# A change to a kernel

A Trainium2 kernel in raw Bass. Each change is traced through the code before it is run; then its result is given, and at the end why.

## The inputs

From the reference program:

~~~python
kernel_name = 'mk_prb_d1_jaxref_r8_5d4ddb'
_drawn_inputs = setup_inputs
def setup_inputs(seed: int=0):
    np.random.seed(seed)
    _w = jnp.asarray
    def _L0_attn_setup():
        import jax, jax.numpy as jnp
        import numpy as np
        B, S, D = (2, 256, 128)
        H, DH = (16, 64)
        SCALE = DH ** (-0.5)
        key = jax.random.key(seed)
        ks = jax.random.split(key, 5)
        def w(k, shape):
            return jax.random.normal(k, shape, dtype=jnp.float32) * 0.02
        return {'x': jax.random.normal(ks[0], (B, S, D), dtype=jnp.float32), 'Wq': w(ks[1], (D, H * DH)), 'Wk': w(ks[2], (D, H * DH)), 'Wv': w(ks[3], (D, H * DH)), 'Wo': w(ks[4], (H * DH, D)), 'bo': jnp.zeros((D,), dtype=jnp.float32)}
    _L0_attn_in = _L0_attn_setup()
    def _L0_ffn_setup():
        import jax, jax.numpy as jnp
        import numpy as np
        B, T, D, E = (4, 128, 128, 8)
        HD = 4 * D
        key = jax.random.key(seed)
        k1, k2, k3, k4 = jax.random.split(key, 4)
        std = 0.5 * D ** (-0.5)
        bound = 3.0 ** 0.5 * std
        x = jax.random.normal(k1, (B, T, D), dtype=jnp.float32)
        router_w = jax.random.normal(k2, (E, D), dtype=jnp.float32) * 0.02
        expert_fc = jax.random.uniform(k3, (E, D, HD), dtype=jnp.float32, minval=-bound, maxval=bound)
        expert_proj = jax.random.normal(k4, (E, D, HD), dtype=jnp.float32) * 0.02
        return {'x': x, 'router_w': router_w, 'expert_fc': expert_fc, 'expert_proj': expert_proj}
    _L0_ffn_in = _L0_ffn_setup()
    _d = {'L0_attn_x': _L0_attn_in['x'], 'L0_attn_Wq': _L0_attn_in['Wq'], 'L0_attn_Wk': _L0_attn_in['Wk'], 'L0_attn_Wv': _L0_attn_in['Wv'], 'L0_attn_Wo': _L0_attn_in['Wo'], 'L0_attn_bo': _L0_attn_in['bo'], 'L0_ffn_router_w': _L0_ffn_in['router_w'], 'L0_ffn_expert_fc': _L0_ffn_in['expert_fc'], 'L0_ffn_expert_proj': _L0_ffn_in['expert_proj']}
    _x0 = _d['L0_attn_x']
    _d['L0_attn_x'] = jax.random.normal(jax.random.fold_in(jax.random.key(seed), 1), (1, 2048, 128), dtype=_x0.dtype)
    del _x0
    return _d
def setup_inputs(seed=0):
    import zlib
    import numpy as np
    out = dict(_drawn_inputs(seed))
    spreads = {'L0_attn_bo': (0.0, 0.316)}
    factors = {'L0_attn_Wq': 8.0, 'L0_attn_Wk': 8.0, 'L0_attn_Wv': 8.0, 'L0_attn_Wo': 8.0}
    for name, (base, spread) in spreads.items():
        noise = np.random.default_rng([zlib.crc32(name.encode()), seed]).standard_normal(out[name].shape)
        drawn = base * np.exp(spread * noise) if base else spread * noise
        out[name] = jnp.asarray(drawn.astype(out[name].dtype))
    for name, factor in factors.items():
        out[name] = (out[name] * factor).astype(out[name].dtype)
    return out
~~~

## The kernel

This version passes the check below. Parts that the changes do not touch are left out, as marked.

~~~python
from contextlib import ExitStack
import numpy as np
import concourse.bass as bass
from concourse import mybir
F32 = mybir.dt.float32
F32R = mybir.dt.float32r
U32 = mybir.dt.uint32
I32 = mybir.dt.int32
ALU = mybir.AluOpType
ACT = mybir.ActivationFunctionType
AX = mybir.AxisListType
S, D, H, DH = 2048, 128, 16, 64
E, HD = 8, 512
P = 128
NT = S // P
QB = 512
JB = S // QB
TB = QB // P
PAIRS = H // 2
NB = PAIRS * JB
NC = HD // P
SCALE = DH ** -0.5
EPS = 1e-5
class Lin:
    def __init__(self, off, coef=0, i=None):
        self.off, self.coef, self.i = off, (coef if i is not None else 0), i
    def __add__(self, k):
        return Lin(self.off + k, self.coef, self.i)
    def __sub__(self, k):
        return self + (-k)
    def __floordiv__(self, k):
        assert self.coef % k == 0
        return Lin(self.off // k, self.coef // k, self.i)
    def __mod__(self, k):
        assert self.coef % k == 0
        return self.off % k
    def place(self, a, r=0):
        v = a * self.off + r
        return v if self.i is None else self.i * (a * self.coef) + v
    def times(self, a, r=0):
        assert self.i is None or a * self.off + r >= 1
        return self.place(a, r)
def wait(eng, sem, value):
    if isinstance(value, int) and value <= 0:
        return
    eng.wait_ge(sem, value)
def address(eng, value):
    return value if isinstance(value, int) else eng.snap(value)
SQ = 32
LEAD = 8
UNITS = 2 * TB * JB
QS = 2
AT_Q, AT_WO, AT_ON = 12, 13, 6
AT_V, AT_K, AT_LOW = (1, 2, 6, 8), (1, 6), 5
# ... lines 55 to 61 left out
def layer(nc, x, wq, wk, wv, wo, bo, router_wT, fc, projT, out):
    with ExitStack() as ctx:
        def sb(name, shape, dt=F32):
            return ctx.enter_context(nc.sbuf_tensor(name, shape, dt))
        def sem(name):
            return ctx.enter_context(nc.semaphore(name))
        def bank(name, n=1):
            return ctx.enter_context(nc.psum_tensor(name, [P, n * QB], F32))
        Y = sb("Y", [P, NT, D])
        xT, xhi, xlo = sb("xT", [P, S]), sb("xhi", [P, S], F32R), sb("xlo", [P, S], F32R)
        ident, ones = sb("ident", [P, P]), sb("ones", [P, P])
        own = [slice(0, DH), slice(DH, P)]
        other = [slice(DH, P), slice(0, DH)]
        maxrow = [slice(DH, DH + 1), slice(0, 1)]
        K1, K2 = ([[sb(f"{n}_{k}{h}", [P, S], F32R) for h in range(2)] for k in range(2)] for n in ("K1", "K2"))
        Q1, Q2 = ([[sb(f"{n}_{k}{h}", [P, QB], F32R) for h in range(2)] for k in range(QS)] for n in ("Q1", "Q2"))
        V = sb("V", [P, NT, P])
        high, low = (sb(n, [P, QB], F32R) for n in ("high", "low"))
# ... lines 80 to 82 left out
        wo_s = [sb(f"wo{k}", [P, D]) for k in range(2)]
        EX = [[sb(f"ex{h}{k}", [P, QB]) for k in range(NT)] for h in range(2)]
# ... lines 85 to 90 stand in the diff
        bob, eps = sb("bob", [P, D]), sb("eps", [P, 1])
        rw = sb("rw", [P, E])
# ... lines 93 to 106 left out
        sorted_x = nc.dram_tensor("sorted_x", (TILES * P, D), F32, kind="Internal").ap()
        sorted_y = nc.dram_tensor("sorted_y", (TILES * P, D), F32, kind="Internal").ap()
        osb, rd = sb("osb", [P, QB]), sb("rd", [P, QB])
        turned = rd
# ... lines 111 to 118 left out
        MB, SB = ([a[:, k * QB:(k + 1) * QB] for k in range(3)] for a in (MB_all, SB_all))
        OB, XB = bank("OB"), bank("XB")
        t_s, t_m, t_pv, t_q, t_k, t_v, t_den, t_wo = (
            sem(f"t_{n}") for n in ("s", "m", "pv", "q", "k", "v", "den", "wo"))
        a_e, a_o, a_q, a_k, a_w, a_v = (
            [sem("a_e0"), sem("a_e1")], *(sem(f"a_{n}") for n in ("o", "q", "k", "w", "v")))
        v_m, v_nm, v_mrow, v_q, v_k, v_w, v_rd, v_y = (
            sem(f"v_{n}") for n in ("m", "nm", "mrow", "q", "k", "w", "rd", "y"))
        sums = [[sem(f"sum{h}_{k}") for k in range(2)] for h in range(2)]
        g_on, g_k0, a_k0 = sem("g_on"), sem("g_k0"), sem("a_k0")
        d_one = [sem(f"d_one{k}") for k in range(2)]
        d_x, d_c = [sem(f"d_x{j}") for j in range(JB)], sem("d_c")
        v_half, v_mv, a_std, v_rs, v_xn, t_x, a_x, g_lo, g_y, g_i, g_z = (sem(n_) for n_ in (
            "v_half", "v_mv", "a_std", "v_rs", "v_xn", "t_x", "a_x", "g_lo", "g_y", "g_i", "g_z"))
        t_lg, t_rk, v_r, v_mask, v_slot, v_own = (
            sem(n_) for n_ in ("t_lg", "t_rk", "v_r", "v_mask", "v_slot", "v_own"))
        d_sort = [sem(f"d_sort{k}") for k in range(2)]
        d_tile, d_tok, v_tok, t_up, t_down, a_up, a_res, g_hid, d_res, d_back, v_back = (
            sem(n_) for n_ in ("d_tile", "d_tok", "v_tok", "t_up", "t_down", "a_up", "a_res", "g_hid", "d_res",
                               "d_back", "v_back"))
# ... lines 139 to 145 stand in the diff
        d_out, d_xn, d_xb, g_back = sem("d_out"), sem("d_xn"), sem("d_xb"), sem("g_back")
        TD = P // SQ * 16
        QD, KD, MD = 6 * 16, 6 * 16, 2 * 16
        def units(n, kt, h):
            g = 2 * kt + h
            if n.off == NB - 1:
# ... lines 152 to 160 left out
        def ring_before(n, i):
            return (n, i - 3) if i >= 3 else (n - 1, i - 3 + UNITS)
# ... lines 163 to 169 stand in the diff
        def batches(kt):
            return {4: [(0, 4)], 8: [(4, 4)], 12: [(8, 4)], NT - 1: [(12, 3)]}.get(kt, [])
        def added(n, kt):
# ... lines 173 to 179 stand in the diff
            return []
        def schedule(eng, first, block, last):
            first()
            block(Lin(0))
            for n in range(1, NB):
                block(Lin(n))
            last()
        def before(n, limit):
# ... lines 188 to 197 stand in the diff
        FIRST_S = 3
        LAST = [SB[0:2], MB[0:2]]
# ... lines 200 to 217 left out
        def chunk(a, j):
            return a[:, j * TB:(j + 1) * TB, :]
        def over(a, n):
# ... lines 221 to 226 stand in the diff
            @block.sync
            def _(sp):
                def load_w(pair):
                    k, cols = pair % 2, bass.ds(address(sp, pair.place(P)), P)
                    wait(sp, t_v, pair.times(JB, -JB))
                    for n, w in enumerate((wq, wk, wv)):
                        sp.dma_start(wraw[k][:, n, :], w[:, cols]).then_inc(d_w[k], 16)
                def load_wo(pair):
                    rows = bass.ds(address(sp, pair.place(P)), P)
                    if pair.i is not None or pair.off:
                        wait(sp, t_wo, pair.times(JB, 1 - JB))
                    sp.dma_start(wo_s[pair % 2][:, :], wo[rows, :]).then_inc(d_wo[pair % 2], 16)
                def copy(dst, src, s):
# ... lines 240 to 246 stand in the diff
                        copy(Q2[k][h][own[h], :], high[own[h], :], d_q[k])
                        copy(Q1[k][h][other[h], :], low[own[h], :], d_q[k])
                def spread_k(pair, c):
                    k, q = pair % 2, slice(c * QB, (c + 1) * QB)
                    wait(sp, v_k, pair.times(JB, c + 1 - JB))
                    for h in range(2):
                        copy(K1[k][h][own[h], q], high[own[h], :], d_k[k])
                        copy(K1[k][h][other[h], q], high[own[h], :], d_k[k])
                        copy(K2[k][h][own[h], q], low[own[h], :], d_k[k])
                def spread_k0(c):
                    q = slice(c * QB, (c + 1) * QB)
                    sp.wait_ge(a_k0, c + 1)
                    for h in range(2):
                        copy(K1[0][h][other[h], q], K1[0][h][own[h], q], d_k0[c])
                def spread_q0():
# ... lines 262 to 270 stand in the diff
                def place_max(m):
                    k = m % QS
                    wait(sp, v_mrow, m.times(1, 1))
                    wait(sp, g_z, 4 + 2 * QS if m.off else 4)
                    for h in range(2):
                        copy(Q2[k][h][maxrow[h], :], mrow[h * TB:(h + 1) * TB, :], d_nm[k])
# ... lines 277 to 280 left out
                def spread_rd(n):
                    wait(sp, d_row, n.times(16, 16))
                    for h in range(2):
                        sp.dma_start(rd[own[h], :], rows_rd[h:h + 1, :].to_broadcast([DH, QB])).then_inc(d_rd, 16)
                def load_tokens(r):
                    wait(sp, v_tok, r.times(1))
                    rows = sorted_x[bass.ds(r.place(P), P), :].rearrange("(i a) d -> a i d", a=SQ)
                    for j in range(P // SQ):
                        sp.dma_start(tok[j * SQ:(j + 1) * SQ, :].rearrange("a (i b) -> a i b", b=SQ),
                                     rows[:, :, j * SQ:(j + 1) * SQ]).then_inc(d_tok, 16)
# ... lines 291 to 308 left out
                def first():
                    xv = x.rearrange("o (t p) d -> p (o t) d", p=P)
                    for j in range(JB):
                        sp.dma_start(chunk(Y, j), chunk(xv, j)).then_inc(d_x[j], 16)
                    load_w(Lin(0))
                    sp.dma_start(rw[:, :], router_wT).then_inc(d_c, 16)
                    sp.dma_start(bob[:, :], bo.rearrange("(o d) -> o d", o=1).to_broadcast([P, D])).then_inc(d_c, 16)
# ... lines 316 to 337 stand in the diff
                    place_ones(1)
                def one(n):
                    pair = n // JB
                    if n % JB == 1 and n.off < NB - 2 * JB:
                        load_w(pair + 2)
                    if n.off == 0:
                        sp.dma_start(sorted_x.rearrange("(r p) d -> p r d", p=P), under(res[:, :], TILES)).then_inc(d_res, 16)
# ... lines 345 to 375 left out
                def last():
                    ov = out.rearrange("o (t p) d -> p (o t) d", p=P)
                    for j in range(JB - 1):
                        sp.wait_ge(v_y, NB - JB + j + 1)
                        sp.wait_ge(g_back, j + 1)
                        sp.dma_start(chunk(ov, j), chunk(Y, j)).then_inc(d_out, 16)
                    for q in range(TB):
                        k = NT - TB + q
                        sp.wait_ge(v_y, NB + q)
                        sp.dma_start(ov[:, k:k + 1, :], Y[:, k:k + 1, :]).then_inc(d_out, 16)
                    sp.wait_ge(d_out, 16 * (JB - 1 + TB))
                schedule(sp, first, one, last)
            @block.gpsimd
            def _(pool):
                def add(n, kt, h):
# ... lines 391 to 397 left out
                    pool.tensor_tensor(a[:, :], src[:, :], EX[h][kt][:, :], ALU.add).then_inc(done, 1)
                def normalise(n):
                    wait(pool, d_rd, n.times(32, 32))
                    wait(pool, a_o, n.times(1, 1))
                    pool.tensor_tensor(on[:, :], osb[:, :], rd[:, :], ALU.mult).then_inc(g_on, 1)
                def square(r):
                    wait(pool, a_up, r.times(1, 1))
                    pool.tensor_tensor(hid[:, :], up[:, :], up[:, :], ALU.mult).then_inc(g_hid, 1)
                def indexed(k):
                    return bass.IndirectOffsetOnAxis(ap=slot[:, k:k + 1], axis=0)
                def low_x(j):
                    q = slice(j * QB, (j + 1) * QB)
                    pool.wait_ge(a_x, j + 1)
                    pool.tensor_tensor(xlo[:, q], xT[:, q], xhi[:, q], ALU.subtract).then_inc(g_lo, 1)
                def low_k0(c):
                    q = slice(c * QB, (c + 1) * QB)
# ... lines 414 to 419 stand in the diff
                    for k in ks:
                        pool.wait_ge(d_xb, 32 * (k // (2 * TB) + 1))
                        pool.indirect_dma_start(sorted_x, indexed(k), to_sort[k // TB % 2][:, k % TB, :], None).then_inc(d_sort[2 * k // NT], 16)
# ... lines 423 to 427 left out
                def first():
# ... lines 429 to 442 left out
                    for a, n, step, base in ((falling, E, -1, E), (tokens_in, NT, P, 0), (tile_no, TILES, 1, 0)):
                        ins = pool.iota(a[:, :], [[step, n]], base=base, channel_multiplier=0,
                                        allow_small_or_imprecise_dtypes=True)
                    ins.then_inc(g_i, 1)
                    pool.wait_ge(g_i, 6)
                    k_zeros, q_zeros = ([t[h][other[h], :] for t in ts for h in range(2)] for ts in (K2, Q2))
                    def zero(z):
                        pool.memset(z.bitcast(F32), 0.0).then_inc(g_z, 1)
                    for z in k_zeros[:2] + q_zeros[:2]:
# ... lines 452 to 476 stand in the diff
                    for kt in range(1, NT):
                        if kt == AT_ON and not (n.i is None and n.off == 0):
# ... lines 479 to 481 left out
                        if on_pool(n, kt):
                            add(n, kt, 0)
                        add(n, kt, 1)
                        if (n.off, kt) in SORT:
# ... lines 486 to 491 stand in the diff
                    for j in range(JB - 1):
                        pool.tensor_tensor(chunk(Y, j), chunk(Y, j), chunk(back, j), ALU.add).then_inc(g_back, 1)
                schedule(pool, first, one, last)
            @block.scalar
            def _(act):
                def exps(n, kt):
                    for h in range(2):
                        wait(act, t_s, n.times(2 * NT, 2 * kt + h + 1))
                        if n.off:
                            wait(act, t_pv, (n - 1).times(NT, NT))
                            wait(act, sums[h][(n - 1) % 2], added(n - 1, kt))
                        elif kt < JB and h == 1:
                            act.wait_ge(d_xn, 16 * JB)
                        act.activation(EX[h][kt][:, :], SB[bank_of(n, 2 * kt + h)][:, :], ACT.Exp).then_inc(a_e[h], 1)
                def split_w(pair):
                    k = pair % 2
                    wait(act, d_w[k], (pair // 2).times(48, 48))
                    wait(act, t_q, pair.times(JB, -JB))
# ... lines 510 to 518 stand in the diff
                    if kind == "k":
                        wait(act, t_k, pair.times(JB, c + 1))
                        staging_free(act, "k", pair, c)
                        act.activation(high[:, :], XB[:, :], ACT.Copy).then_inc(a_k, 1)
                    else:
                        wait(act, t_v, pair.times(JB, c + 1))
                        wait(act, t_pv, pair.times(NT * JB))
                        act.activation(V[:, c * TB:(c + 1) * TB, :].rearrange("p t d -> p (t d)"),
                                       (START_Q if pair.off + c == 0 else XB)[:, :], ACT.Copy).then_inc(a_v, 1)
                def take_o(n):
                    wait(act, t_pv, n.times(NT, NT))
                    act.activation(osb[:, :], OB[:, :], ACT.Copy).then_inc(a_o, 1)
                def root(j):
                    c = slice(j * TB, (j + 1) * TB)
                    act.wait_ge(v_mv, j + 1)
                    act.activation(std[:, c], mean_var[:, c, 1:2].rearrange("p t o -> p (t o)"), ACT.Sqrt,
                                   bias=eps[:, 0:1]).then_inc(a_std, 1)
                def turned(j):
                    q = slice(j * QB, (j + 1) * QB)
                    act.wait_ge(t_x, j + 1)
                    act.activation(xhi[:, q], TX[j][:, :], ACT.Copy)
                    act.activation(xT[:, q], TX[j][:, :], ACT.Copy).then_inc(a_x, 1)
                def high_k0(c):
                    act.wait_ge(t_k, c + 1)
                    for h in range(2):
                        ins = act.activation(K1[0][h][own[h], c * QB:(c + 1) * QB], START[c][own[h], :], ACT.Copy)
                    ins.then_inc(a_k0, 1)
                def copy_k0(c):
                    act.activation(EX[0][c][:, :], START[c][:, :], ACT.Copy).then_inc(a_k, 1)
                def high_q0():
                    act.wait_ge(t_q, 1)
# ... lines 550 to 555 stand in the diff
                def take_result(r):
                    wait(act, t_down, r.times(1, 1))
                    wait(act, d_res, r.times(16, 16))
                    act.activation(res[:, :], XB[:, 0:D], ACT.Copy).then_inc(a_res, 1)
                def first():
                    act.wait_ge(g_i, 2)
# ... lines 562 to 582 stand in the diff
                            elif kind == "q":
                                high_q(Lin(c))
# ... lines 585 to 602 left out
            def _(dve):
                def maxima(m, i, u=None):
                    u = i if u is None else u
                    wait(dve, t_m, m.times(UNITS, i + 1))
                    dve.tensor_reduce(mx[:, m % 2, u:u + 1], MB[bank_of(m, i)][:, :], AX.X, ALU.max).then_inc(v_m, 1)
# ... lines 608 to 618 left out
                def turn_max(m):
# ... lines 620 to 623 left out
                    for j in range(P // SQ):
                        squares = slice(j * SQ, (j + 1) * SQ)
                        ins = dve.transpose(mrow[:, squares].bitcast(F32), nm[squares, :].bitcast(F32))
                    ins.then_inc(v_mrow, 1)
                def add(n, kt):
# ... lines 629 to 635 left out
                    dve.tensor_tensor(a[:, :], src[:, :], EX[0][kt][:, :], ALU.add).then_inc(sums[0][n % 2], 1)
# ... lines 637 to 639 left out
                def low_w(pair):
                    k = pair % 2
                    wait(dve, a_w, pair.times(1, 1))
                    dve.tensor_tensor(wlo[k][:, :, :], wraw[k][:, 0:2, :], whi[k][:, :, :], ALU.subtract).then_inc(v_w, 1)
                def statistics(j):
                    tiles = range(j * TB, (j + 1) * TB)
                    dve.wait_ge(d_x[j], 16)
                    for k in tiles:
                        ins = dve.bn_stats(halves[:, k, :], Y[:, k, :])
                    ins.then_inc(v_half, 1)
                    dve.wait_ge(v_half, j + 1)
# ... lines 651 to 671 stand in the diff
                    ins.then_inc(v_r, 1)
                    dve.wait_ge(v_r, routed[0])
                def choose():
# ... lines 675 to 682 left out
                    dve.tensor_tensor(mask[:, :, :], pick[:, :, :], under(top[:, :], E), ALU.is_equal).then_inc(v_mask, 1)
# ... lines 684 to 721 left out
                def take_back():
                    dve.wait_ge(d_back, 16 * NT)
                    dve.wait_ge(v_y, NB - 2)
                    dve.tensor_tensor(chunk(Y, JB - 1), chunk(Y, JB - 1), chunk(back, JB - 1), ALU.add).then_inc(v_back, 1)
                def low_q(m):
                    wait(dve, a_q, m.times(1, 1))
                    dve.scalar_tensor_tensor(out=low[:, :], in0=XB[:, :], scalar=SCALE, in1=high[:, :],
                                             op0=ALU.mult, op1=ALU.subtract).then_inc(v_q, 1)
                def low_k(pair, c):
                    wait(dve, a_k, pair.times(JB, c + 1))
                    dve.tensor_tensor(low[:, :], XB[:, :], high[:, :], ALU.subtract).then_inc(v_k, 1)
                def fold_sums(n, h):
# ... lines 734 to 738 left out
                    dve.transpose(turned[:, :], acc[h][n % 2][:, :]).then_inc(v_turn, 1)
                    wait(dve, v_turn, n.times(2, h + 1))
                    dve.tensor_reduce(part[:, h * QB // SQ:(h + 1) * QB // SQ], turned[:, :].rearrange("p (t k) -> p t k", k=SQ),
                                      AX.X, ALU.add).then_inc(v_part, 1)
                def sum_parts(n, step):
                    if step in (1, 2):
                        wait(dve, v_part, n.times(2, 2))
                        for j in (2 * step - 2, 2 * step - 1):
                            ins = dve.transpose(parts[:, j * SQ:(j + 1) * SQ], part[j * SQ:(j + 1) * SQ, :])
                        ins.then_inc(v_parts, 1)
                    if step == 3:
                        wait(dve, v_parts, n.times(2, 2))
                        dve.tensor_reduce(den[:, :], parts[:, :].rearrange("t (j b) -> t b j", j=P // SQ), AX.X, ALU.add)                           .then_inc(v_den, 1)
                    if step == 4:
                        wait(dve, v_den, n.times(1, 1))
                        wait(dve, d_row, n.times(16))
# ... lines 755 to 777 stand in the diff
                    minus_max(Lin(0))
                    turn_max(Lin(0))
                    choose()
                    for u in range(MIDDLE):
                        maxima(Lin(1), u)
                    for part in range(3):
                        rank(part)
                def one(n):
                    for kt in range(NT):
# ... lines 787 to 789 left out
                        if 0 < n.off < NB - 1:
                            late = n.off - 1 in LATE
                            if late and kt == 1:
                                fold_sums(n - 1, 1)
                            sum_parts(n - 1, kt - late)
# ... lines 795 to 801 stand in the diff
                            low_q(n + 2)
                        if n.off == NB - 1 and kt == AT_WO:
                            sum_up(n - 1)
                    if n.off < NB - 1:
                        minus_max(n + 1)
# ... lines 807 to 812 stand in the diff
                            find_owners()
                        if n.off not in LATE:
                            fold_sums(n, 1)
                        if n.off == NB - 2:
# ... lines 817 to 821 left out
                def last():
                    def sum_head(q, h):
                        y = Y[:, NT - TB + q, :]
                        if h == 0:
                            dve.wait_ge(v_back, 1)
                            dve.wait_ge(t_wo, NB + q // 2)
                        else:
                            dve.wait_ge(v_y0, q + 1)
                        dve.scalar_tensor_tensor(out=y, in0=LAST[q // 2][h][:, q * P:(q + 1) * P], scalar=rd[:, 2 * q + h:2 * q + h + 1],
                                                 in1=y, op0=ALU.mult, op1=ALU.add).then_inc((v_y0, v_y)[h], 1)
                    dve.wait_ge(t_den, 1)
                    dve.reciprocal(rd[:, 0:2 * TB], XB[:, 0:2 * TB]).then_inc(v_rd, 1)
# ... lines 834 to 839 left out
                schedule(dve, first, one, last)
            @block.tensor
            def _(pe):
                freed = [(a_x, JB)]
                def take_spare(sem_, value):
                    if freed[0]:
# ... lines 846 to 853 stand in the diff
                    mm.then_inc(t_x, 1)
                def logits(j):
                    if j == 0:
                        pe.wait_ge(a_k, 3)
                        pe.wait_ge(d_c, 32)
                    for k in range(j * TB, (j + 1) * TB):
# ... lines 860 to 862 left out
                def ranks():
                    take_spare(v_mask, 2)
                    pe.wait_ge(g_i, 6)
                    pe.wait_ge(v_mask, 1)
                    chosen = mask[:, :, :].rearrange("p e t -> p (e t)")
                    pe.matmul(XB[:, 0:NT * E], before_p[:, :], chosen, start=True, stop=True)
                    pe.matmul(XB[:, NT * E:2 * NT * E], ones[:, :], chosen, start=True, stop=True).then_inc(t_rk, 1)
# ... lines 870 to 882 left out
                def high_scores(n, kt, h):
# ... lines 884 to 887 left out
                    elif bank_of(n, 2 * kt + h) == 2:
# ... lines 889 to 891 left out
                    pe.matmul(SB[bank_of(n, 2 * kt + h)][:, :], K1[par][h][:, keys], Q1[k][h][:, :], start=True, stop=False)
                def low_scores(n, kt, h):
                    par, k, keys = (n // JB) % 2, n % QS, slice(kt * P, (kt + 1) * P)
# ... lines 895 to 900 stand in the diff
                    u = i if u is None else u
                    h, q, c = u // (TB * JB), u // JB % TB, u % JB
                    par, k = (m // JB) % 2, m % QS
                    m0, i0 = ring_before(m, i)
# ... lines 905 to 911 stand in the diff
                        q_ready(pe, m)
                        k_ready(pe, m // JB)
                    pe.matmul(MB[bank_of(m, i)][:, :], Q1[k][h][:, q * P:(q + 1) * P],
                              K1[par][h][:, c * QB:(c + 1) * QB], start=True, stop=True).then_inc(t_m, 1)
                def max_pair(p):
# ... lines 917 to 923 stand in the diff
                    for h in range(2):
                        pe.matmul(PAIR[p % 2][:, h * QB:(h + 1) * QB], Q1[0][h][own[h], q * P:(q + 1) * P],
                                  K1[0][h][own[h], c * QB:(c + 1) * QB], start=True, stop=True).then_inc(t_m, 1)
                def times_v(n, kt, tiles):
                    if kt == 0:
# ... lines 929 to 931 left out
                        wait(pe, a_v, (n // JB).times(JB, JB))
                    for k in range(kt, kt + tiles):
# ... lines 934 to 936 left out
                        for h in (0, 1) if (k - kt) % 2 == 0 else (1, 0):
                            mm = pe.matmul(OB[own[h], :], V[:, k, own[h]], EX[h][k][:, :],
                                           start=(k == 0), stop=(k == NT - 1))
                    mm.then_inc(t_pv, tiles)
                def split_product(w, par, c, XB):
                    q = slice(c * QB, (c + 1) * QB)
                    pe.matmul(XB[:, :], whi[par][:, w, :], xhi[:, q], start=True, stop=False)
                    pe.matmul(XB[:, :], wlo[par][:, w, :], xhi[:, q], start=False, stop=False)
# ... lines 945 to 951 stand in the diff
                    if kind == "k":
                        if bank is XB:
                            take_spare(v_k, pair.times(JB, c + 1 - JB))
                        wait(pe, v_w, pair.times(1, 1))
# ... lines 956 to 962 stand in the diff
                        for k in range(TB):
                            tok = slice((c * TB + k) * P, (c * TB + k + 1) * P)
                            mm = pe.matmul((START_Q if pair.off + c == 0 else XB)[:, k * P:(k + 1) * P], xT[:, tok], wraw[pair % 2][:, 2, :],
                                           start=True, stop=True)
                        mm.then_inc(t_v, 1)
                def project(n):
                    take_spare(v_y, n.times(1, 1))
# ... lines 970 to 976 left out
                def first():
                    pe.wait_ge(g_i, 5)
                    def warm(bank, times):
                        for _ in range(times):
                            pe.matmul(bank[:, 0:P], ones[:, :], ones[:, :], start=True, stop=True)
                    def first_k(c):
                        pe.wait_ge(g_lo, c + 1)
                        if c >= 2:
                            pe.wait_ge(a_k, c - 1)
                        make_kv("k", Lin(0), c, START[c])
                    def first_q():
                        pe.wait_ge(v_w, 1)
                        pe.wait_ge(a_x, 1)
# ... lines 990 to 997 stand in the diff
                    turn_x(0)
# ... lines 999 to 1007 stand in the diff
                            if kind == "t":
                                turn_x(c)
                            elif kind == "k":
                                first_k(c)
                            elif kind == "v":
                                make_kv("v", Lin(0), c)
# ... lines 1014 to 1017 left out
                            elif kind == "w":
                                pe.wait_ge(a_v, 1)
                                warm(START_Q, c)
                    for u in range(MIDDLE):
                        max_unit(Lin(1), u)
# ... lines 1023 to 1030 stand in the diff
                        for h in range(2):
                            if not start or 2 * kt + h >= FIRST_S:
# ... lines 1033 to 1036 left out
                        if has_tile(n):
                            if kt == AT_UP:
                                expert_up(n - TILE0)
                            if kt == AT_DOWN:
# ... lines 1041 to 1048 stand in the diff
                            project(n - 1)
                        if n.off == NB - 1:
                            for tile, tiles in batches(kt):
                                times_v(n, tile, tiles)
                    if n.off < NB - 1:
# ... lines 1054 to 1056 left out
                def last():
# ... lines 1058 to 1067 left out
                    pe.wait_ge(a_o, NB)
                    pe.wait_ge(v_m, UNITS * NB)
# ... lines 1070 to 1076 left out
def kernel(L0_attn_x, L0_attn_Wq, L0_attn_Wk, L0_attn_Wv, L0_attn_Wo, L0_attn_bo, L0_ffn_router_w, L0_ffn_expert_fc,
# ... lines 1078 to 1081 left out
    ins = {
# ... lines 1083 to 1086 left out
    ins = {n: np.ascontiguousarray(a) for n, a in ins.items()}
# ... lines 1088 to 1092 left out
~~~

## The check

Each version is built for the chip and then run in the instruction-level simulator with its race detector on. The run must end, and the outputs must be finite and agree with the reference within bounds. A version can fail by a data race, a semaphore race, a deadlock, NaN or inf, wrong values, a read of memory that it has not written, or a refusal by the build. The simulator fills memory that was never written with NaN and refuses most reads of bytes that still belong to an earlier tile. The race detector takes semaphore waits and drains, with what follows from them, as order. Queue order serves between TensorE's matmuls and transposes, except in the row-tile case below; on another engine it does not order a compute instruction's write after an earlier compute instruction's read, whatever the distance. It also counts as data races, when nothing orders them, two engines on one PSUM bank and 32-partition quadrant, reads included; two matmuls from different row tiles of one tiling mode into one bank and quadrant; and two Pool instructions in which different Q7 cores both read or both write the same 16 partitions, the cores being counted from each operand's start partition. A wait on an engine's compute instruction covers its earlier compute instructions. Most reads of SBUF or PSUM bytes last written under another tensor's name are refused, padding included.

## Change 1, to the kernel above

~~~diff
--- before.py
+++ after.py
@@ -85,6 +85,7 @@
         acc = [[sb(f"acc{h}{k}", [P, QB]) for k in range(2)] for h in range(2)]
         xn = [EX[1][j][:, :].rearrange("p (t d) -> p t d", d=D) for j in range(JB)]
         xn_rows = nc.dram_tensor("xn_rows", (S, D), F32, kind="Internal").ap()
+        q_start, q_low = EX[0][JB][:, :], EX[0][JB + 1][:, :].bitcast(F32R)
         back = K1[0][0][:, :].bitcast(F32).rearrange("p (t d) -> p t d", d=D)
         halves, mean_var = sb("halves", [P, NT, 6]), sb("mean_var", [P, NT, 2])
         std, rstd = sb("std", [P, NT]), sb("rstd", [P, NT])
@@ -139,7 +140,7 @@
         d_q, d_nm = ([sem(f"d_{n}{k}") for k in range(QS)] for n in ("q", "nm"))
         d_k, d_w, d_wo = ([sem(f"d_{n}{k}") for k in range(2)] for n in ("k", "w", "wo"))
         d_k0 = [sem(f"d_k0{c}") for c in range(JB)]
-        d_q0 = sem("d_q0_")
+        d_q0, a_q0, g_q0, g_xn = sem("d_q0_"), sem("a_q0"), sem("g_q0"), sem("g_xn")
         v_y0 = sem("v_y0")
         v_turn, v_part, v_parts, v_den, v_row, d_row, d_rd = (
             sem(n_) for n_ in ("v_turn", "v_part", "v_parts", "v_den", "v_row", "d_row", "d_rd"))
@@ -163,7 +164,7 @@
         def on_dve(n):
             if n.off == NB - 1:
                 return {t: [t] for t in range(1, NT)}
-            first = 11 if n.off == 0 else 9 if n.off in (1, 2, 3, NB - 4, NB - 3, NB - 2) else 10
+            first = 9 if n.off in (0, 1, 2, 3, NB - 4, NB - 3, NB - 2) else 10
             return {NT: list(range(first, NT))}
         def on_pool(n, kt):
             return all(kt not in tiles for tiles in on_dve(n).values())
@@ -173,7 +174,7 @@
             return (n // 2).times(NT - 1, max(kt, 1))
         def kv_job(n, kt):
             j, pair = n.off % JB, n // JB
-            if j == 0 and kt in AT_V and (n.off or kt >= AT_V[2]):
+            if j == 0 and n.off and kt in AT_V:
                 return [("v", pair, AT_V.index(kt))]
             if j in (1, 2) and n.off < NB - JB and kt in AT_K:
                 return [("k", pair + 1, 2 * (j - 1) + AT_K.index(kt))]
@@ -188,10 +189,10 @@
             return n.i is not None or n.off < limit
         def q_ready(eng, m):
             wait(eng, d_q[m % QS], (m // QS).times(QD, QD))
-        BETWEEN = {0: (("t", 2),), 1: (("t", 3), ("v", 0)), 2: (("k", 2),), 3: (("v", 1),), 4: (("k", 3),), 5: (("w", 2),),
-                   6: (("q", 1),), 7: (("r", 0),), 8: (("w", 2),), 9: (("r", 1),), 10: (("w", 2),), 11: (("r", 2),),
-                   12: (("w", 2),), 13: (("r", 3),), 14: (("w", 2),), 15: ()}
-        TX = [MB[0], MB[1], XB, XB]
+        BETWEEN = {0: (), 1: (("t", 2),), 2: (("k", 1),), 3: (("v", 0),), 4: (("t", 3),), 5: (("k", 2),), 6: (("v", 1),),
+                   7: (("k", 3),), 8: (("q", 1),), 9: (("r", 0),), 10: (("v", 2),), 11: (("r", 1),), 12: (("v", 3),),
+                   13: (("w", 2),), 14: (("w", 2),), 15: (("r", 2), ("r", 3))}
+        TX = [MB[0], XB, XB, XB]
         START_Q, START = MB[2], [OB, SB[2], OB, SB[2]]
         PAIR = [a[:, 0:2 * QB] for a in (MB_all, SB_all)]
         MIDDLE = 3
@@ -221,6 +222,8 @@
             return a.unsqueeze(2).to_broadcast([P, a.shape[1], n])
         def under(a, n):
             return a.unsqueeze(1).to_broadcast([P, n, a.shape[1]])
+        def normalised(j):
+            return (v_xn, j + 1) if j < 2 else (g_xn, j - 1)
         def has_tile(n):
             return TILE0 <= n.off < TILE0 + TILES
         with nc.Block() as block:
@@ -240,7 +243,7 @@
                     sp.dma_start(dst.bitcast(F32), src.bitcast(F32)).then_inc(s, 16)
                 def spread_q(m):
                     k = m % QS
-                    wait(sp, v_q, m.times(1, 1))
+                    wait(sp, v_q, m.times(1))
                     wait(sp, t_s, 2 * NT * (m.off - 1))
                     for h in range(2):
                         copy(Q1[k][h][own[h], :], high[own[h], :], d_q[k])
@@ -262,9 +265,10 @@
                     sp.wait_ge(a_q, 1)
                     for h in range(2):
                         copy(Q2[0][h][own[h], :], Q1[0][h][own[h], :], d_q0)
-                    sp.wait_ge(v_q, 1)
-                    for h in range(2):
-                        copy(Q1[0][h][other[h], :], low[own[h], :], d_q0)
+                def spread_low_q0():
+                    sp.wait_ge(g_q0, 2)
+                    for h in range(2):
+                        copy(Q1[0][h][other[h], :], q_low[own[h], :], d_q0)
                 def place_ones(k):
                     for h in range(2):
                         sp.dma_start(K2[k][h][maxrow[h], :].bitcast(F32), ones[0:NT, :]).then_inc(d_one[k], 16)
@@ -316,22 +320,26 @@
                     sp.wait_ge(g_i, 5)
                     sp.wait_ge(g_z, 4)
                     place_ones(0)
-                    for j in range(JB):
-                        sp.wait_ge(v_xn, j + 1)
+                    def store_xn(j):
+                        sp.wait_ge(*normalised(j))
                         sp.dma_start(xn_rows[j * QB:(j + 1) * QB, :].rearrange("(t p) d -> p t d", p=P), xn[j]).then_inc(d_xn, 16)
+                    store_xn(0)
+                    store_xn(1)
+                    spread_q0()
                     spread_k0(0)
+                    store_xn(2)
+                    store_xn(3)
+                    load_w(Lin(1))
                     spread_k0(1)
-                    spread_q0()
+                    load_wo(Lin(0))
                     spread_k0(2)
-                    load_w(Lin(1))
-                    load_wo(Lin(0))
                     spread_k0(3)
+                    spread_q(Lin(1))
+                    spread_low_q0()
                     sp.wait_ge(d_q0, 64)
                     sp.sem_inc(d_q[0], QD)
-                    spread_q(Lin(1))
                     for c in range(JB):
                         sp.wait_ge(d_k0[c], 32)
-                    sp.wait_ge(g_k0, 2 * JB)
                     sp.sem_inc(d_k[0], JB * KD)
                     place_max(Lin(0))
                     sp.wait_ge(g_z, 4 + 2 * QS)
@@ -414,6 +422,21 @@
                     pool.wait_ge(a_k, c + 1)
                     for h in range(2):
                         pool.tensor_tensor(K2[0][h][own[h], q], EX[0][c][own[h], :], K1[0][h][own[h], q], ALU.subtract)                            .then_inc(g_k0, 1)
+                def low_q0():
+                    pool.wait_ge(a_q0, 1)
+                    for h in range(2):
+                        pool.tensor_tensor(q_low[own[h], :], q_start[own[h], :], Q1[0][h][own[h], :], ALU.subtract).then_inc(g_q0, 1)
+                def rows(j):
+                    pool.wait_ge(v_rs, j + 1)
+                    for k in range(TB):
+                        t = j * TB + k
+                        ins = pool.tensor_scalar(xn[j][:, k, :], Y[:, t, :], mean_var[:, t, 0:1], rstd[:, t:t + 1],
+                                                 ALU.subtract, ALU.mult)
+                    ins.then_inc(g_xn, 1)
+                def add_bias(j):
+                    pool.wait_ge(*normalised(j))
+                    pool.wait_ge(d_c, 32)
+                    pool.tensor_tensor(chunk(Y, j), chunk(Y, j), under(bob[:, :], TB), ALU.add).then_inc(g_y, 1)
                 def sort_tokens(ks):
                     pool.wait_ge(v_slot, 1)
                     pool.wait_ge(d_res, 16)
@@ -452,25 +475,20 @@
                         zero(z)
                     pool.wait_ge(g_z, 4)
                     low_x(0)
-                    pool.wait_ge(g_lo, 1)
-                    for z in q_zeros[2:4]:
-                        zero(z)
-                    pool.wait_ge(g_z, 6)
+                    rows(2)
                     low_x(1)
-                    pool.wait_ge(g_lo, 2)
+                    rows(3)
                     low_x(2)
                     low_x(3)
                     pool.wait_ge(g_lo, 4)
-                    for c in range(JB):
+                    low_k0(0)
+                    low_q0()
+                    for c in range(1, JB):
                         low_k0(c)
                     pool.wait_ge(g_k0, 2 * JB)
-                    for z in q_zeros[4:] + k_zeros[2:]:
+                    for z in q_zeros[2:] + k_zeros[2:]:
                         zero(z)
                     pool.wait_ge(g_z, 4 + 2 * QS)
-                    pool.wait_ge(d_c, 32)
-                    for j in range(JB):
-                        pool.wait_ge(v_xn, j + 1)
-                        pool.tensor_tensor(chunk(Y, j), chunk(Y, j), under(bob[:, :], TB), ALU.add).then_inc(g_y, 1)
                 def one(n):
                     if n.off == 0:
                         pool.wait_ge(v_slot, 1)
@@ -486,6 +504,8 @@
                             sort_tokens((SORT.index((n.off, kt)),))
                         if (n.off, kt) in FETCH:
                             fetch_results((FETCH.index((n.off, kt)),))
+                    if n.off < JB:
+                        add_bias(n.off)
                 def last():
                     pool.wait_ge(d_back, 16 * NT)
                     pool.wait_ge(v_y, NB - 1)
@@ -510,9 +530,7 @@
                     act.activation(whi[k][:, :, :], wraw[k][:, 0:2, :], ACT.Copy).then_inc(a_w, 1)
                 def high_q(m):
                     wait(act, t_q, m.times(1, 1))
-                    if m.off == 1:
-                        act.wait_ge(d_q0, 64)
-                    else:
+                    if m.off > 1:
                         staging_free(act, "q", m)
                     act.activation(high[:, :], XB[:, :], ACT.Copy, scale=SCALE).then_inc(a_q, 1)
                 def kv(kind, pair, c):
@@ -550,6 +568,8 @@
                     for h in range(2):
                         ins = act.activation(Q1[0][h][own[h], :], START_Q[own[h], :], ACT.Copy, scale=SCALE)
                     ins.then_inc(a_q, 1)
+                def copy_q0():
+                    act.activation(q_start, START_Q[:, :], ACT.Copy, scale=SCALE).then_inc(a_q0, 1)
                 def rectify(r):
                     wait(act, t_up, r.times(1, 1))
                     act.activation(up[:, :], XB[:, :], ACT.Relu).then_inc(a_up, 1)
@@ -562,21 +582,22 @@
                     act.activation(up[:, 0:1], eps[:, 0:1], ACT.Sqrt)
                     root(0)
                     split_w(Lin(0))
+                    turned(0)
                     root(1)
-                    turned(0)
-                    turned(1)
                     root(2)
-                    root(3)
                     high_q0()
                     high_k0(0)
-                    high_k0(1)
+                    root(3)
+                    turned(1)
+                    copy_q0()
                     for p in range(UNITS // 2):
                         for kind, c in BETWEEN[p]:
                             if kind == "t":
                                 turned(c)
-                                copy_k0(c - 2)
                             elif kind == "k":
                                 high_k0(c)
+                                if c == 1:
+                                    copy_k0(0)
                                 copy_k0(c)
                             elif kind == "v":
                                 kv("v", Lin(0), c)
@@ -651,21 +672,17 @@
                     for k in tiles:
                         ins = dve.bn_aggr(mean_var[:, k, :], halves[:, k, :])
                     ins.then_inc(v_mv, 1)
-                def rows(j):
+                def inverse(j):
                     c = slice(j * TB, (j + 1) * TB)
                     dve.wait_ge(a_std, j + 1)
                     dve.reciprocal(rstd[:, c], std[:, c]).then_inc(v_rs, 1)
+                def rows(j):
+                    inverse(j)
                     dve.wait_ge(v_rs, j + 1)
                     for k in range(j * TB, (j + 1) * TB):
                         ins = dve.tensor_scalar(xn[j][:, k - j * TB, :], Y[:, k, :], mean_var[:, k, 0:1], rstd[:, k:k + 1],
                                                 ALU.subtract, ALU.mult)
                     ins.then_inc(v_xn, 1)
-                def low_q0():
-                    dve.wait_ge(a_q, 1)
-                    for h in range(2):
-                        ins = dve.scalar_tensor_tensor(out=low[own[h], :], in0=START_Q[own[h], :], scalar=SCALE,
-                                                       in1=Q1[0][h][own[h], :], op0=ALU.mult, op1=ALU.subtract)
-                    ins.then_inc(v_q, 1)
                 routed = [0]
                 def step(ins):
                     routed[0] += 1
@@ -755,23 +772,23 @@
                         dve.reciprocal(row[:, :], den[:, :]).then_inc(v_row, 1)
                 def sum_up(n):
                     wait(dve, t_wo, n.times(1, 1))
-                    if n.off == 0:
-                        dve.wait_ge(g_y, JB)
+                    if n.off < JB:
+                        dve.wait_ge(g_y, n.off + 1)
                     y = Y[:, (n % JB) * TB:(n % JB + 1) * TB, :].rearrange("p t d -> p (t d)")
                     dve.tensor_tensor(y, XB[:, :], y, ALU.add).then_inc(v_y, 1)
                 def first():
                     statistics(0)
                     rows(0)
+                    low_w(Lin(0))
                     statistics(1)
-                    low_w(Lin(0))
+                    statistics(2)
                     rows(1)
-                    statistics(2)
+                    inverse(2)
                     statistics(3)
-                    rows(2)
-                    rows(3)
-                    low_q0()
                     for p in range(UNITS // 2):
                         maxima_pair(p)
+                        if p == 0:
+                            inverse(3)
                         for kind, c in BETWEEN[max(p - 1, 0)]:
                             if kind == "q":
                                 low_q(Lin(c))
@@ -795,7 +812,7 @@
                         for kind, pair, c in kv_job(n, kt):
                             if kind == "k":
                                 low_k(pair, c)
-                        if kt == AT_LOW and n % JB == 0 and n.off < NB - JB:
+                        if kt == AT_LOW and n % JB == 0 and 0 < n.off < NB - JB:
                             low_w(n // JB + 1)
                         add_own(n, kt)
                         if n.off < NB - 2 and kt == AT_Q:
@@ -807,6 +824,8 @@
                         turn_max(n + 1)
                         if n.off:
                             sum_up(n - 1)
+                        else:
+                            low_w(Lin(1))
                         add_own(n, NT)
                         fold_sums(n, 0)
                         if n.off == 0:
@@ -846,8 +865,8 @@
                         wait(pe, *freed[0])
                     freed[0] = (sem_, value)
                 def turn_x(j):
-                    pe.wait_ge(v_xn, j + 1)
-                    if j == 3:
+                    pe.wait_ge(*normalised(j))
+                    if j > 1:
                         pe.wait_ge(a_x, j)
                     for k in range(TB):
                         mm = pe.transpose(TX[j][:, k * P:(k + 1) * P], xn[j][:, k, :], ident[:, :])
@@ -895,6 +914,8 @@
                     if kt == 0 and h == 0:
                         wait(pe, d_nm[k], (n // QS).times(MD, MD))
                         wait(pe, d_one[par], 32)
+                    if n.off == 0 and kt % TB == 0 and h == 0:
+                        pe.wait_ge(g_k0, 2 * (kt // TB + 1))
                     pe.matmul(SB[bank_of(n, 2 * kt + h)][:, :], K2[par][h][:, keys], Q2[k][h][:, :],
                               start=False, stop=True).then_inc(t_s, 1)
                 def max_unit(m, i, u=None):
@@ -905,7 +926,7 @@
                     if m.off > 1 or i >= 3:
                         wait(pe, v_m, m0.times(UNITS, i0 + 1))
                     elif i == 0:
-                        pe.wait_ge(v_q, 1)
+                        pe.wait_ge(a_v, 1)
                     else:
                         pe.wait_ge(v_m, UNITS - 2)
                     if i == 0 and (m.i is not None or m.off):
@@ -917,7 +938,7 @@
                     q, c = p % TB, p // TB
                     wait(pe, v_m, 2 * p - 2)
                     if p == 0:
-                        pe.wait_ge(a_x, 2)
+                        pe.wait_ge(a_x, 1)
                         pe.wait_ge(a_q, 1)
                     if q == 0:
                         pe.wait_ge(a_k0, c + 1)
@@ -945,7 +966,7 @@
                     return pe.matmul(XB[:, :], whi[par][:, w, :], xlo[:, q], start=False, stop=True)
                 def make_q(m, bank=XB):
                     if bank is XB:
-                        take_spare(v_q, m.times(1, 1))
+                        take_spare(v_q, m.times(1))
                     wait(pe, v_w, (m // JB).times(1, 1))
                     split_product(0, (m // JB) % 2, m % JB, bank).then_inc(t_q, 1)
                 def make_kv(kind, pair, c, bank=XB):
@@ -956,7 +977,7 @@
                         split_product(1, pair % 2, c, bank).then_inc(t_k, 1)
                     else:
                         if pair.off + c == 0:
-                            pe.wait_ge(v_q, 1)
+                            pe.wait_ge(a_q0, 1)
                         else:
                             take_spare(a_v, pair.times(JB, c + 1))
                         wait(pe, d_w[pair % 2], (pair // 2).times(48, 48))
@@ -990,8 +1011,7 @@
                         q = slice(0, QB)
                         pe.matmul(START_Q[:, :], whi[0][:, 0, :], xhi[:, q], start=True, stop=False)
                         pe.matmul(START_Q[:, :], wlo[0][:, 0, :], xhi[:, q], start=False, stop=False)
-                        turn_x(1)
-                        warm(XB, 2)
+                        warm(XB, 3)
                         pe.wait_ge(g_lo, 1)
                         pe.matmul(START_Q[:, :], whi[0][:, 0, :], xlo[:, q], start=False, stop=True).then_inc(t_q, 1)
                     warm(XB, 12)
@@ -999,9 +1019,8 @@
                     warm(XB, 4)
                     first_q()
                     first_k(0)
-                    warm(XB, 3)
-                    first_k(1)
-                    warm(XB, 3)
+                    turn_x(1)
+                    warm(SB[0], 5)
                     for p in range(UNITS // 2):
                         max_pair(p)
                         for kind, c in BETWEEN[p]:
@@ -1023,8 +1042,9 @@
                     pe.wait_ge(v_m, UNITS)
                     for g in range(FIRST_S):
                         high_scores(Lin(0), g // 2, g % 2)
-                    pe.wait_ge(v_q, 2)
-                    warm(XB, 6)
+                    pe.wait_ge(a_v, JB)
+                    warm(XB, 4)
+                    ranks()
                 def one(n):
                     start = n.i is None and n.off == 0
                     for kt in range(NT):
@@ -1041,8 +1061,6 @@
                                 expert_down(n - TILE0)
                         for job in kv_job(n, kt):
                             make_kv(*job)
-                        if start and kt == 0:
-                            ranks()
                         if n.off < NB - 2 and kt == AT_Q:
                             make_q(n + 2)
                         if n.off == NB - 1 and kt == AT_WO:
~~~

### Trace

1. The diff in order, without judgement.
- `q_start` and `q_low` become views of `EX[0][4]` and `EX[0][5]`. Semaphores `a_q0`, `g_q0`, `g_xn` are added.
- `on_dve` starts at tile 9 for block 0. `kv_job` gives block 0 no "v" job.
- `BETWEEN` and `TX` change: banks MB[0] and XB, with V and K projections at other pairs.
- `normalised(j)` selects `v_xn` for j<2, else `g_xn`.
- SP: `spread_q` waits one less. The low half of Q0 comes from `q_low`. The start order changes, and `sp.wait_ge(g_k0, 2 * JB)` is removed.
- Pool: `low_q0`, `rows` and `add_bias` are new; the zero fills move.
- ACT: `copy_q0` is new, copies are reordered, and the `d_q0` wait goes.
- DVE: `inverse` is split from `rows`, `low_q0` is gone, and `sum_up` and `low_w` change.
- PE: `turn_x` waits, a `g_k0` wait in `low_scores`, changed `v_q` counts, and `ranks` moved.

2. New views: who writes `q_start` and `q_low` first? ACT `copy_q0` writes `EX[0][4]` and increments `a_q0`. Pool waits for 1, then writes `q_low` in both halves and increments `g_q0` to 2. SP waits for 2 before copying. No unwritten read arises; names are the EX tensors' own.

3. When may `exps(0,4)` overwrite `q_start`? It waits for `t_s` >= 9, from `low_scores(0,4,0)`, which first waits `g_k0` >= 2*(4//4+1) = 4. Pool issues `low_k0(0)`, `low_q0()`, `low_k0(1)`, so count 4 covers `low_q0`. The SP read of `EX[0][5]` is covered by `sp.wait_ge(d_q0, 64)` before `sem_inc(d_q[0], QD)`, the count `q_ready` awaits before block 0's scores. These two tiles are safe.

4. `d_q0` arithmetic: `spread_q0` makes 2 copies (32) and `spread_low_q0` makes 2 (32), total 64. The inc of 96 follows it. Consistent.

5. Q counts: `high_q0` takes `a_q` to 1 and `high_q(1)` to 2; `low_q(1)` waits for 2 and raises `v_q` to 1. `spread_q(Lin(1))` waits `times(1)` = 1. For m=2, PE's `take_spare` later awaits 1 for m=1 and 2 for m=2. The counts match the removed DVE increment.

6. The TX banks: `turn_x(1)` writes XB; `turn_x(2)` waits `a_x` >= 2 and `turn_x(3)` waits 3, so each XB reuse follows ACT's reads. The first `take_spare` waits (`a_x`, 4), before V chunk 1. `max_pair(0)` writes MB[0] after `a_x` >= 1. `warm(SB[0], 5)` precedes max_pair(1) on the same queue. START_Q is re-used by V chunk 0 after `a_q0` >= 1, an ACT instruction later than `high_q0`. Clean.

7. `rows` on Pool: SBUF operands and [P,1] scalars of one dtype. It waits `v_rs` j+1, whose DVE reciprocal follows `v_mv` through ACT's `a_std`. `g_xn` is 1 after j=2 and 2 after j=3, matching `normalised`. `add_bias(j)` writes Y chunk j after `v_xn` or `g_xn`; `sum_up(j)` waits `g_y` >= j+1. The chunk was read for statistics before `v_mv`, so Y is ordered.

8. The zero fills: 4 early, then `q_zeros[2:]` (2) and `k_zeros[2:]` (2), total 8 = 4 + 2*QS. `place_max(1)` and `place_ones(1)` await 8. Good.

9. The removed wait `sp.wait_ge(g_k0, 2 * JB)` had two effects: K2 data ready, and Pool's reads of the staging tiles finished. The first is replaced by `pe.wait_ge(g_k0, 2 * (kt // TB + 1))`: kt=0 waits 2, kt=4 waits 4, kt=8 waits 6, kt=12 waits 8. Columns kt*128 of chunk kt//4 are then written, so K2 reads are ordered.

10. Does it also cover the staging reads? `copy_k0(c)` writes `EX[0][c]`, and Pool `low_k0(c)` reads `EX[0][c][own[h], q-range]` for c = 0..3. The staging tile is indexed by c, while the new wait goes by kt//4. `exps(0,0)` writes `EX[0][0]` after `t_s` >= 1, behind `g_k0` >= 2, which covers `low_k0(0)`. Fine for tile 0.
Now kt=1, h=0: `exps` waits `t_s` >= 3, with no `t_pv` or `sums` wait since n.off is 0, and no `d_xn` since h is 0. `low_scores(0,1,0)` has kt % TB = 1, so PE has seen only `g_k0` >= 2. ACT then writes `EX[0][1]`, which Pool `low_k0(1)` reads before raising `g_k0` to 4. `EX[0][2]` needs 6 and `EX[0][3]` needs 8, and both have the same count of 2 behind them.

11. Could another chain carry it? `d_k[0]` now follows only `d_k0[c]` >= 32, copies of K1 that await `a_k0`. `d_q[0]` follows `g_q0` >= 2, before `low_k0(1)` on Pool. `place_max(0)` waits only `g_z` >= 4, raised before. SP's wait for `g_z` 8 stands after `place_max(0)`, and gates `place_ones(1)`, not `d_nm[0]` or `d_one[0]`. `max_unit(1, ...)` needs `d_q[1]` and `d_k[0]`, neither behind late Pool work. `ranks` needs `g_i`, `v_mask`. `d_xn` depends on `g_xn` 2, before `low_k0`. ACT's V, Q and K work in the start awaits PE only. Parts of ACT's and PE's bodies are left out, but no printed line supplies the edge. The Trainium skill's big-picture page says engines run in parallel and meet only through semaphores, so nothing else holds ACT behind Pool.

12. Could it deadlock? PE at kt=4 waits `g_k0` 4, Pool needs `a_k` >= 2 from the start, and no cycle forms. Moving `ranks` before `one(0)` needs `v_mask` 1 from `choose`, which follows the pair maxima and `turn_max(0)`; PE has already issued what they need. `first_k(3)` waits `a_k` >= 2 while `copy_k0(0)` and (1) precede it. No hang.

13. Weighing. The queues, counts and banks check out, but the write-after-read on `EX[0][1..3]` between ACT `exps(0,1..3)` and Pool `low_k0(1..3)` has lost its only printed order. In time Pool may well have finished, so values could be right; the detector works by ordering and would report it anyway. The forecast is a data race in SBUF, met in the first tiles of block 0.

Verdict before the run: it fails with a data race (chance of passing: 14 in 100).

### Result

The version failed with a data race.

~~~text
RaceCondition: Single-core race (core 0)
WRITE(ex01) without proper synchronization with prior op READ(ex01) which is Pool instruction #39, but this WRITE is only synchronized with Pool instructions through #38.
Prior Instruction I-1486 :  PL TensorTensor wait:S[a_k]>=2 out=[dt.float32r@K2_00_set+512:[[2048, 64], [1, 512]]] in=[dt.float32@ex01_set:[[512, 64], [1, 512]], dt.float32r@K1_00_set+512:[[2048, 64], [1, 512]]] op=AluOpType.subtract  update:S[g_k0]++1
Current Instruction I-4090 : ACT Activation wait:S[t_s]>=3 out=[dt.float32@ex01_set:[[512, 128], [1, 512]]] in=[dt.float32@SB_set+1024:[[1536, 128], [1, 512]], 0, 1, 0] func=ActivationFunctionType.Exp  update:S[a_e0]++1
~~~

## Trying a fix

Step 10 found this: Pool #39 is `low_k0(1)`, h=0, still reading `ex01`; ACT I-4090 is `exps(0,1)` behind `t_s` >= 3, synchronized through #38 only. Each overwrite of `EX[0][0..3]` needs its own Pool count. Waiting in `exps` keeps PE's looser wait.

~~~diff
--- before.py
+++ after.py
@@ -521,4 +521,6 @@
                             wait(act, t_pv, (n - 1).times(NT, NT))
                             wait(act, sums[h][(n - 1) % 2], added(n - 1, kt))
+                        elif kt < JB and h == 0:
+                            act.wait_ge(g_k0, 2 * kt + 2)
                         elif kt < JB and h == 1:
                             act.wait_ge(d_xn, 16 * JB)
~~~

`low_k0(c)` brings `g_k0` to 2*c+2, so counts 2, 4, 6 and 8 order both Pool reads before each overwrite of tiles 0 to 3. Tiles 4 and 5 keep the orders of step 3. ACT issued the copies that Pool needs in its start, so no cycle should form. The remaining risk is a second fault hidden by this one, likely in the reordered start or the left-out staging counts. Chance of passing: 83 in 100.

The patched version passed the check.

The pass confirms that the added waits order the overwrites for the check; the patched version was not run on a chip. The patch cures the fault and keeps the staged PE waits. It gives up ACT's freedom to overwrite tiles 1 to 3 before Pool is done; for tile 0 PE's wait already gave count 2, so that overwrite needed no added count. "still reading" overstates the message, which reports missing order. The message names tile 1 alone; that tiles 2 and 3 had the same gap rests on step 10.

## Why change 1 failed

The deciding rule comes from the check: a write after another engine's read needs a semaphore path. Before the change SP's `sp.wait_ge(g_k0, 2 * JB)` stood ahead of `sp.sem_inc(d_k[0], JB * KD)`, so all eight Pool subtractions preceded the K release. The Trainium skill's big-picture page calls unsynchronised concurrent access a real hazard, so a chip could subtract from exponentials; whether its timing does so is not run.

The trace in hindsight. The forecast was right, with the reported kind of fault, tile and engines. Step 10 decided it; step 11 looked for other paths and rightly found none.

One false statement in step 11: "`place_max(0)` waits only `g_z` >= 4". It also waits `v_mrow` >= 1, a DVE chain that printed lines do not put behind `low_k0(1)`, so the conclusion holds. The same step's "only" for `d_k[0]` is too narrow: that `sem_inc` also stands behind SP's earlier waits, `g_q0` >= 2 among them, but none of the printed ones reaches `low_k0(1)`. Step 10 is wrong on one detail: `low_k0(c)` reads `EX[0][c][own[h], :]`, all columns of the tile, while the range `q` selects columns of `K1` and `K2` only; the overlap with the overwrite stands.

Step 3 rested partly on left-out lines for `q_ready` before block 0's scores; the Pool count in the message agrees with it. Step 11's doubt about an unseen edge is settled: the read was unordered. The patched version's pass fits the findings of steps 4 to 9 and 12 that counts, banks and progress were sound.

To carry over. When one full wait is replaced by staged waits at the consumer of a result, check also the tiles that the producer reads: if they are reused, each overwrite must be ordered after the producer's read of that tile, and a staged wait that goes by another index may not do it.
